# A change to a kernel

A Trainium2 kernel in raw Bass. Each change is traced through the code before it is run; then its result is given, and at the end why.

## The inputs

From the reference program:

~~~python
kernel_name = 'mk_recurrent_d2_jaxref_r8_56ee85'
~~~

The reference program's inputs, by name, type and shape:

~~~text
L0_attn_x: float32 [4, 1024, 128]
L0_attn_Wq: float32 [128, 128]
L0_attn_Wk: float32 [128, 128]
L0_attn_Wv: float32 [128, 128]
L0_attn_Wproj: float32 [128, 128]
L0_attn_lq1: float32 [8]
L0_attn_lk1: float32 [8]
L0_attn_lq2: float32 [8]
L0_attn_lk2: float32 [8]
L0_ffn_w_gate: float32 [352, 128]
L0_ffn_w_up: float32 [352, 128]
L0_ffn_w_down: float32 [128, 352]
L1_attn_Wq: float32 [128, 128]
L1_attn_Wk: float32 [128, 128]
L1_attn_Wv: float32 [128, 128]
L1_attn_Wo: float32 [128, 128]
L1_attn_norm_const: float32 [1, 16, 1, 1]
L1_ffn_wg: float32 [8, 128]
L1_ffn_w1: float32 [8, 256, 128]
L1_ffn_w3: float32 [8, 256, 128]
L1_ffn_w2: float32 [8, 128, 256]
~~~

## The kernel

This version passes the check below. Parts that the changes do not touch are left out, as marked.

~~~python
import math
from contextlib import ExitStack, contextmanager
import numpy as np
import concourse.bass as bass
from concourse import mybir
F32 = mybir.dt.float32
F16 = mybir.dt.float16
U32 = mybir.dt.uint32
ALU = mybir.AluOpType
ACT = mybir.ActivationFunctionType
AX = mybir.AxisListType
ds = bass.ds
P = 128
BATCH, T, C = 4, 1024, 128
TILES = BATCH * T // P
GT = 4
GROUPS = TILES // GT
GN = GT * P
HEADS0 = 8
SUB = 2 * HEADS0
HD = 8
QUADS = 4
PAIRS = QUADS // 2
RB = P // QUADS
# ... lines 25 to 31 left out
EXPERTS, EI = 8, 256
TB = T // P
FIRST, EARLIER = BATCH - 1, BATCH - 2
ROOM = BATCH * TB
PLACES = EXPERTS * (ROOM + 1)
SEEN = (FIRST * 2 * T + EXPERTS * (P - 1)) // P
ROW = C + 2
BODY = 6
TRIO = BODY // 2
BODIES = -(-((BATCH * 2 * T + EXPERTS * (P - 1)) // P) // BODY)
# ... lines 42 to 45 left out
LISTS = (0, HELD * BODY, BODIES * BODY)
# ... lines 47 to 59 left out
def bcast(ap, axis, n):
    wide = ap.unsqueeze(axis)
    shape = list(wide.shape)
    shape[axis] = n
    return wide.broadcast_to(shape)
def once(eng, sem, count):
    if not (isinstance(count, int) and count <= 0):
        eng.wait_ge(sem, count)
# ... lines 68 to 71 left out
        def sb(name, cols, dt=F32):
            return ctx.enter_context(nc.sbuf_tensor(f"{label}_{name}", [P, cols], dt))[:, :]
        def bank(name, banks=1, dt=F32):
            return ctx.enter_context(nc.psum_tensor(f"{label}_{name}", [P, banks * (512 if dt == F32 else 1024)], dt))[:, :]
        def sem(name):
            sems.append(nc.alloc_semaphore(name=f"{label}_{name}"))
            return sems[-1]
# ... lines 79 to 81 left out
def load_x(eng, io, m, b, start=0, end=KB):
    src = io["L0_attn_x"].rearrange("b (t p) c -> b p t c", p=P)[b]
    dst = m.x[:, b * T:(b + 1) * T].rearrange("p (t c) -> p t c", c=C)
    return eng.dma_start(dst[:, start:end], src[:, start:end])
def project_phase(nc, io, m):
# ... lines 87 to 98 stand in the diff
        ps_xt = bank("ps_xt")
        ps_qkv = bank("ps_qkv", 4)
        ps_turn = [bank(f"ps_turn{i}", 1, F16) for i in range(2)]
        FP4 = 6 * P + INNER
        fp4_power, fp4_ratio = sb("fp4_power", FP4), sb("fp4_ratio", FP4)
        fp4_amax, fp4_scale, fp4_inverse = (sb(f"fp4_{n}", FP4 // BLK) for n in ("amax", "scale", "inverse"))
# ... lines 105 to 107 left out
        x_in, fp4_in = [sem(f"x_in{b}") for b in range(1, BATCH)], sem("fp4_in")
        x_first, att_in, rope_in, small_in = [sem(f"x_first{i}") for i in range(2)], sem("att_in"), sem("rope_in"), sem("small_in")
# ... lines 110 to 116 left out
        w_dst = [m.gu_w[:, 0:INNER], m.gu_w[:, INNER:2 * INNER]]
        ps_of = [ps_w, ps_xt, ps_w]
        lam_prod, lam_sum = sb("lam_prod", 2 * HD), sb("lam_sum", 2)
        norm_exp, norm_sig = sb("norm_exp", HEADS1), sb("norm_sig", HEADS1)
        norm_raised, norm_step, lam_step = sem("norm_raised"), sem("norm_step"), sem("lam_step")
# ... lines 122 to 131 stand in the diff
        qk_kept = [sem(f"qk_kept{i}") for i in range(QUADS)]
        qkv4 = ps_qkv.rearrange("p (t c) -> p t c", c=512)
        qk_psum = qkv4[:, :, 0:2 * C].rearrange("p t (h d) -> p t h d", d=HD)
        part = [[x.rearrange("p (h s d) -> p h s d", s=4, d=HD) for x in pair] for pair in parts]
# ... lines 136 to 154 stand in the diff
            g, odd = group
            dst = m.qk[:, ds((g - odd) * (QUADS * T) + q * 2 * T, 2 * T)].rearrange("p (w n) -> p w n", w=2)
            return dst[:, :, odd * GN:(odd + 1) * GN], ps_turn[q % 2].rearrange("p (w n) -> p w n", w=2)
        LAST_GROUP = (GROUPS - 1, (GROUPS - 1) % 2)
# ... lines 159 to 225 stand in the diff
                nc.vector.tensor_reduce(v_sum, value_w, AX.X, ALU.add).then_inc(v_summed, 1)
                dve.wait_ge(v_summed, 1)
                nc.vector.scalar_tensor_tensor(out=value_w, in0=bcast(v_sum, 2, 2 * HD), scalar=-1.0 / (2 * HD), in1=value_w,
                                               op0=ALU.mult, op1=ALU.add).then_inc(v_centred, 1)
# ... lines 230 to 234 left out
            def keep_last(q):
                dve.wait_ge(qk_turned[q], GROUPS)
                dst, turned_qk = qk_home(LAST_GROUP, q)
                nc.vector.tensor_copy(dst, turned_qk).then_inc(qk_kept[q], 1)
            def small_factors():
# ... lines 240 to 244 left out
                nc.vector.reciprocal(norm_sig, norm_exp).then_inc(norm_step, 1)
                dve.wait_ge(lam_step, 1)
                nc.vector.tensor_reduce(lam_sum, lam_prod.rearrange("p (a d) -> p a d", d=HD), AX.X, ALU.add).then_inc(lam_step, 1)
            def after(u):
                if u == -2:
                    centre_values()
                    dve.wait_ge(ident_made, 1)
                    nc.vector.tensor_copy(m.ident16, m.ident).then_inc(ident_made, 1)
# ... lines 253 to 262 stand in the diff
                    keep_last(3)
                    dve.wait_ge(w_turned, 3)
                    for i, (_, r) in enumerate(ICH):
                        ins = nc.vector.tensor_copy(m.down_w[0:r, i * P:(i + 1) * P], ps_of[2][0:r, i * P:(i + 1) * P])
# ... lines 267 to 270 left out
            nc.vector.memset(m.eps_rms, RMS_EPS)
            nc.vector.memset(m.eps_ln, LN_EPS).then_inc(eps_made, 1)
            fp4_buf = fp4_amax, fp4_scale, fp4_inverse, fp4_power
            run(dve, body, after)
        @block.sync
        def _(sp):
            for i in range(2):
                load_x(sp, io, m, 0, i * GT, (i + 1) * GT).then_inc(x_first[i], 16)
# ... lines 279 to 283 left out
            for seq in range(1, BATCH):
                load_x(sp, io, m, seq).then_inc(x_in[seq - 1], 16)
# ... lines 286 to 288 left out
            with sp.Fori(0, GROUPS // 2) as it:
                for half in range(2):
                    sp.wait_ge(normed, 2 * it + half + 1)
                    sp.dma_start(m.xn[:, ds((2 * it + half) * GN, GN)], xn[half]).then_inc(xn_saved[half], 16)
            for half in range(2):
                sp.wait_ge(xn_saved[half], 16 * GROUPS // 2)
# ... lines 295 to 301 stand in the diff
                    nc.gpsimd.tensor_tensor(part[odd][0][:, :, 2:4], bcast(rot_h[0], 2, 2), part[odd][0][:, :, 0:2],
                                            ALU.subtract).then_inc(q_low, 1)
# ... lines 304 to 309 stand in the diff
            nc.gpsimd.affine_select(out=m.ident, in_=m.ident, compare_op=ALU.not_equal, fill=1.0, base=0,
                                    pattern=[[-1, P]], channel_multiplier=1).then_inc(ident_made, 1)
            heads = m.block_mask.rearrange("p (h d) -> p h d", d=HD)
            nc.gpsimd.affine_select(out=heads, in_=heads, compare_op=ALU.is_ge, fill=0.0, base=0,
# ... lines 314 to 317 left out
            run(pool, body)
        @block.scalar
        def _(act):
            def keep(group, q):
# ... lines 322 to 376 stand in the diff
            def after(u):
                if u == GROUPS - 2:
# ... lines 379 to 384 stand in the diff
            def stay_awake(n):
                for _ in range(n):
                    nc.tensor.matmul(ps_w[:, 0:P], m.ident, m.ident, start=True, stop=True)
            def turn_quads(group, quads):
                g, odd = group
                for q in quads:
                    if q >= 2:
                        pe.wait_ge(qk_kept[q - 2], g + 1)
                    else:
                        once(pe, qk_kept[q + 2], g)
                    for w in range(2):
                        for j in range(GT):
# ... lines 397 to 444 stand in the diff
                at = 0
                for src, rows, cols in jobs[j]:
                    ins = nc.tensor.transpose(ps_of[j][0:cols, at:at + rows], src, m.ident[0:rows, 0:rows])
                    at += rows
                ins.then_inc(w_turned, 1)
            pe.wait_ge(ident_made, 1)
            run(pe, body)
def chunk_units():
    units = []
    for qc in range(NQC):
        def seg(j, at=0):
            off = max(0, j * P - qc * QC)
            return j, off, at, QC - off
# ... lines 458 to 465 left out
def fp4_part(nc, dve, part, src, buf, out, floor, steps, count):
    amax, scale, inverse, power = buf
    blocks = src.rearrange("p (b k) -> p b k", k=BLK)
    outb = out.rearrange("p (b k) -> p b k", k=BLK)
    if part == 0:
        return nc.vector.tensor_reduce(amax, blocks, AX.X, ALU.max, apply_absolute_value=True).then_inc(steps[0], 1)
    dve.wait_ge(steps[part - 1], count)
    if part == 1:
        nc.vector.tensor_scalar(scale, amax, -1.0 / 6.0, -floor, ALU.mult, ALU.min).then_inc(steps[6], 1)
        dve.wait_ge(steps[6], count)
        return nc.vector.reciprocal(inverse, scale).then_inc(steps[1], 1)
    if part == 2:
        return nc.vector.scalar_tensor_tensor(out=outb, in0=blocks, scalar=-FP4_SHRINK, in1=bcast(inverse, 2, BLK),
# ... lines 479 to 485 left out
    if part == 5:
        return nc.vector.scalar_tensor_tensor(out=out, in0=power, scalar=FP4_BASE, in1=out, op0=ALU.add,
                                              op1=ALU.subtract).then_inc(steps[5], 1)
    return nc.vector.tensor_tensor(outb, outb, bcast(scale, 2, BLK), ALU.mult)
HEAD_SCALE = 1.0 / (2 * HD * (1.0 - LAMBDA_INIT) ** 2)
def normalise_heads(eng, m, u, rec, y):
    n = T // RB
    by_pair = y.rearrange("p (c w d) -> p c w d", w=PAIRS, d=2 * HD)
    for w in range(PAIRS):
        heads = m.ao[:, u * T + w * n * 2 * HD:u * T + (w + 1) * n * 2 * HD].rearrange("p (c d) -> p c d", d=2 * HD)
        ins = eng.tensor_tensor(by_pair[:, :, w], heads, bcast(rec[:, w * n:(w + 1) * n], 2, 2 * HD), ALU.mult)
    return ins
def attention_phase(nc, io, m):
    with phase(nc, "attend") as (sb, bank, sem), ExitStack() as ctx:
        ITER = BATCH * QUADS // 2
# ... lines 501 to 507 left out
        v_slot = [sb(f"v_slot{i}", KB * QUADS * RB) for i in range(2)]
# ... lines 509 to 512 left out
        xq, xq_t = sb("xq", GN), sb("xq_t", GN)
        x_buf = [sb(f"xq_{n}", GN // BLK) for n in ("amax", "scale", "inverse")] + [sb("xq_power", GN)]
        th, h, hq = sb("gate_tanh", INNER), sb("hidden", INNER), sb("hq", INNER)
        h_buf = [sb(f"hq_{n}", INNER // BLK) for n in ("amax", "scale", "inverse")] + [sb("hq_power", INNER)]
        hq_t = sb("hq_t", 3 * P)
        ty = sb("down_tanh", P)
        AO, NH = 2 * KB * RB, 2 * KB * RB // (2 * HD)
# ... lines 520 to 539 left out
        xq_made, x_turned, xt_kept, gate_made, up_made, th_made, u_made, h_made = (sem(n) for n in (
            "xq_made", "x_turned", "xt_kept", "gate_made", "up_made", "th_made", "u_made", "h_made"))
        hq_made, h_turned, h_kept, down_made, ty_made, g_made = (
            sem(n) for n in ("hq_made", "h_turned", "h_kept", "down_made", "ty_made", "g_made"))
        v4 = [x.rearrange("p (j s d) -> p j s d", s=QUADS, d=RB) for x in v_slot]
        GATE, HIDDEN, DOWN, CHUNK = 3, 7, 9, 11
        PERIOD = STEPS // GT
# ... lines 547 to 556 left out
        def at_tile(n, step, tick):
            i, rest = divmod(n - 4 * step - tick, 4 * PERIOD)
            return i if rest == 0 and 0 <= i < GT else None
        def run(eng, place):
            def body(it, first=False):
                for n in range(TICKS):
                    place(it, n)
                    if not first and n + TICKS <= LATE:
                        place(it - 1, n + TICKS)
            body(0, True)
            with eng.Fori(1, ITER - 1) as it:
                body(it)
            body(ITER - 1)
# ... lines 570 to 573 left out
        def _(sp):
# ... lines 575 to 578 left out
            def clear(a):
                sp.dma_start(blank[ds(a, 1)].rearrange("a p r c -> (a p) r c"), bcast(zeros, 1, BLANK)).then_inc(slots_blank, 16)
            sp.wait_ge(zero_made, 1)
            with sp.Fori(1, ITER - 1) as it:
                for slot in range(2):
                    sp.wait_ge(s_made[NU - 1][1], 2 * it + slot + 1)
                    sp.dma_start(qk_slot[slot], m.qk[:, ds((2 * it + slot + 2) * 2 * T, 2 * T)]).then_inc(qk_staged[slot], 16)
# ... lines 586 to 591 left out
        def _(pool):
            def stage_v(it, slot):
                src = m.v[:, ds(it * AO, AO)].rearrange("p (j h d) -> p j h d", h=QUADS, d=2 * HD)
                dst = v4[slot][:, :, :, 0:2 * HD]
                if slot == 0:
                    nc.gpsimd.tensor_copy(dst, src).then_inc(v_staged[slot], 1)
                else:
                    by = bcast(bcast(m.lam, 1, QUADS), 1, KB).broadcast_to([P, KB, QUADS, 2 * HD])
                    nc.gpsimd.tensor_tensor(dst, src, by, ALU.mult).then_inc(v_staged[slot], 1)
            def mask(it, k):
                slot, u = divmod(k, NU)
                for pair in range(2):
                    pool.wait_ge(exp_made[u][pair], 2 * it + slot + 1)
                    pool.sem_inc(mask_go, 1)
                    for _, _, at, _ in UNITS[u][1]:
                        edge = probs(k, pair)[:, :, at:at + P]
# ... lines 608 to 610 left out
            def square_heads(it):
                once(pool, head_var_made, it)
                pool.wait_ge(o_joined[NQC - 1], it + 1)
                ao = m.ao[:, ds(it * AO, AO)]
                nc.gpsimd.tensor_tensor(head_sq, ao, ao, ALU.mult).then_inc(head_squared, 1)
            def quad(it, slot, last=False, heads_of=None):
                for u, (qc, segs) in enumerate(UNITS):
                    k = slot * NU + u
                    if u == 3 and not last:
                        once(pool, pv_made[NU - 1], 2 * it + slot)
# ... lines 621 to 647 left out
        def _(act):
            def exp(it, k, pair):
# ... lines 650 to 657 left out
                nc.scalar.activation(probs(k, pair)[:, :, 0:width], scores[:, :, 0:width], ACT.Exp,
                                     scale=HD ** -0.5).then_inc(exp_made[u][pair], 1)
            def first_heads_dev(n):
                act.wait_ge(head_var_made, 2)
                once(act, first_rec_made, n)
                nc.scalar.activation(first_dev, m.head_var[:, 0:2 * NH], ACT.Sqrt, bias=m.eps_head[:, 0:1],
                                     scale=HEAD_SCALE).then_inc(first_dev_made, 1)
            def place(it, n):
                k, tick = divmod(n, 4)
                if (i := at_tile(n, GATE, 0)) is not None:
                    act.wait_ge(gate_made, 4 * it + i + 1)
                    nc.scalar.activation(th, buffer("gate", i)[:, 0:INNER], ACT.Tanh, scale=0.5).then_inc(th_made, 1)
                if k < STEPS and tick in (1, 3):
                    exp(it, k, tick // 2)
                if (i := at_tile(n, DOWN + 1, 0)) is not None:
                    act.wait_ge(down_made, 4 * it + i + 1)
                    nc.scalar.activation(ty, ps_f[:, 0:P], ACT.Tanh, scale=0.25).then_inc(ty_made, 1)
# ... lines 675 to 678 left out
        def _(dve):
            def divide_o(it, slot, qc):
                maps = o_t[qc].rearrange("p (c d) -> p c d", d=RB)
                dve.wait_ge(o_kept[qc], 2 * it + slot + 1)
                nc.vector.reciprocal(rden, maps[:, :, 2 * HD]).then_inc(den_made[qc], 1)
                dve.wait_ge(den_made[qc], 2 * it + slot + 1)
                dst = (o_scaled[qc].rearrange("p (c d) -> p c d", d=2 * HD) if slot == 0 else maps[:, :, 0:2 * HD])
                nc.vector.tensor_tensor(dst, maps[:, :, 0:2 * HD], bcast(rden, 2, 2 * HD), ALU.mult).then_inc(o_divided[qc], 1)
# ... lines 687 to 695 left out
            def place(it, n):
# ... lines 697 to 702 left out
                if n == 1:
                    dve.wait_ge(x_turned, it + 1)
                    once(dve, up_made, 4 * it)
                    nc.vector.tensor_copy(xq_t, (ps_f if isinstance(it, int) and it == 0 else buffer("x", 0))[:, 0:GN]).then_inc(xt_kept, 1)
# ... lines 707 to 731 left out
                for part, (step, tick) in enumerate(((6, 3), (7, 0), (8, 0), (11, 3), (12, 0), (16, 3), (18, 0))):
                    if n == 4 * step + tick and not (isinstance(it, int) and it == ITER - 1):
                        if part == 2:
                            dve.wait_ge(x_turned, it + 1)
                        round_x(it + 1, part)
                if isinstance(it, int) and it == ITER - 1 and n == FIRST_REC:
                    dve.wait_ge(first_dev_made, 1)
                    nc.vector.reciprocal(first_rec, first_dev).then_inc(first_rec_made, 1)
                if n == LATE:
# ... lines 741 to 744 left out
                    nc.vector.tensor_reduce(m.head_var[:, ds(it * NH, NH)], head_sq.rearrange("p (n d) -> p n d", d=2 * HD),
                                            AX.X, ALU.add).then_inc(head_var_made, 1)
            for part in range(FP4_PARTS):
                round_x(0, part)
            nc.vector.tensor_scalar(m.lam, m.lam_exp[:, 1:2], m.lam_exp[:, 0:1], -LAMBDA_INIT, ALU.subtract, ALU.add).then_inc(lam_made, 1)
# ... lines 750 to 753 left out
        def _(pe):
# ... lines 755 to 766 left out
            def turn_x(it):
                pe.wait_ge(xq_made, it + 1)
                if isinstance(it, int) and it == 0:
                    dst = ps_f
                else:
                    wait_free(it, "x", 0)
                    dst = buffer("x", 0)
                for i in range(GT):
                    ins = nc.tensor.transpose(dst[:, i * P:(i + 1) * P], xq[:, i * P:(i + 1) * P], m.ident)
                ins.then_inc(x_turned, 1)
            def scores(it, k, pair):
# ... lines 778 to 784 left out
                dst = buffer("scores", k, pair)
# ... lines 786 to 872 left out
def linear_stage(nc, io, m, sb, bank, sem):
    HT = 2
    QKV = TB // HT
    NH = TB * HEADS0
# ... lines 877 to 879 left out
    stats, moments, sdev, rstd, shift, pad = (sb(n, c) for n, c in (
# ... lines 881 to 887 left out
    warm = sb("tanh_loaded", 1)
# ... lines 889 to 893 left out
    before, earlier = sb("tokens_before", P), sb("parts_before", PARTS_OF * PARTS_OF)
# ... lines 895 to 907 left out
    after = sb("next_expert", BODIES, U32)
# ... lines 909 to 914 left out
    stat_made, mom_made, sdev_made, rstd_made, shift_made = (sem(n) for n in (
        "stat_made", "mom_made", "sdev_made", "rstd_made", "shift_made"))
    normed, x_turned, xt_kept = ([sem(f"{n}{h}") for h in range(2)] for n in ("normed", "x_turned", "xt_kept"))
# ... lines 918 to 927 left out
    scattered = [sem(f"scattered{u}") for u in range(BATCH)]
    qkv_made, qk_squared, v_kept, nsum_made, nroot_made, nrec_made, qk_normed = (
# ... lines 930 to 934 left out
    half = lambda h: range(h * TB // 2, (h + 1) * TB // 2)
# ... lines 936 to 948 left out
    def sync(sp):
# ... lines 950 to 953 left out
        for u in range(BATCH):
            for h in range(2):
                sp.wait_ge(normed[h], u + 1)
            once(sp, end_normed, u)
            once(sp, row_copied, 16 * u)
            sp.dma_start(rows[1][:, u * TB:(u + 1) * TB, 0:C],
                         rows[0][:, u * TB:(u + 1) * TB, 0:C]).then_inc(row_copied, 16)
    def vector(dve):
        def head_rstd(u):
            dve.wait_ge(hdev_made, 1)
            at = slice(u * NH, (u + 1) * NH)
            nc.vector.reciprocal(hrstd[:, at], hdev[:, at]).then_inc(hrstd_made, 1)
# ... lines 966 to 975 left out
        def first_stat():
# ... lines 977 to 987 left out
            ins.then_inc(stat_made, 1)
            dve.wait_ge(stat_made, 1)
# ... lines 990 to 992 left out
            ins.then_inc(mom_made, 1)
        def stat(u):
# ... lines 995 to 997 left out
            ins.then_inc(stat_made, 1)
            dve.wait_ge(stat_made, u + 1)
# ... lines 1000 to 1002 left out
            ins.then_inc(mom_made, 1)
        def norm_terms(u):
            dve.wait_ge(sdev_made, u + 1)
            once(dve, normed[1], u)
            nc.vector.reciprocal(rstd, sdev).then_inc(rstd_made, 1)
            dve.wait_ge(rstd_made, u + 1)
            nc.vector.scalar_tensor_tensor(out=shift, in0=moments.rearrange("p (t k) -> p t k", k=2)[:, :, 0], scalar=-1.0,
                                           in1=rstd, op0=ALU.mult, op1=ALU.mult).then_inc(shift_made, 1)
# ... lines 1011 to 1039 left out
        def norm_sums(u, part):
            dve.wait_ge(qk_squared[part], u + 1)
            nc.vector.tensor_reduce(nsum, qk_sq.rearrange("p (n d) -> p n d", d=HD), AX.X, ALU.add).then_inc(nsum_made[part], 1)
        def norm_qk(u, part):
            dve.wait_ge(nroot_made[part], u + 1)
            nc.vector.reciprocal(nrec, nroot).then_inc(nrec_made[part], 1)
# ... lines 1046 to 1048 left out
            dve.wait_ge(v_kept[part], u + 1)
            dst = qk_tile[:, part * HT:(part + 1) * HT].rearrange("p t (h d) -> p t h d", d=HD)
            nc.vector.scalar_tensor_tensor(out=dst, in0=bcast(nrec.rearrange("p (t h) -> p t h", t=HT), 3, HD), scalar=1e12,
                                           in1=bank_pair(part)[:, :, 0:2 * C].rearrange("p t (h d) -> p t h d", d=HD),
                                           op0=ALU.min, op1=ALU.mult).then_inc(qk_normed[part], 1)
# ... lines 1054 to 1067 left out
        def hold(n):
            nc.vector.tensor_tensor(held[n], reached, start, ALU.subtract).then_inc(counted, 1)
# ... lines 1070 to 1072 left out
        def count_first():
            tiles = until[:, EXPERTS:2 * EXPERTS]
# ... lines 1075 to 1085 left out
        square = lambda x, V: x[:, 0:V * V].rearrange("p (a b) -> p a b", b=V)
        def lead_parts(g):
            S = PARTS if g else 1
            V, B = S * EXPERTS, min(S + 1, PARTS) * EXPERTS
# ... lines 1090 to 1096 left out
        def end_parts(g):
            V = PARTS_OF if g else EXPERTS
            nc.vector.tensor_tensor(jump[:, 0:V], jump[:, 0:V], n_tiles[:, 0:V], ALU.subtract)
            next(nc.vector.tensor_reduce(end[:, 0:V], square(lead[g], V), AX.X, ALU.add), g, 4)
        def code_tiles(g):
            V = PARTS_OF if g else EXPERTS
# ... lines 1103 to 1113 left out
        def place_tiles(g):
            at, width = slice(LISTS[g], LISTS[g + 1]), LISTS[g + 1] - LISTS[g]
# ... lines 1116 to 1119 left out
            nc.vector.tensor_scalar(off, off, ROUND_MAGIC, ROUND_MAGIC, ALU.add, ALU.subtract).then_inc(tile_offs, 1)
# ... lines 1121 to 1130 left out
        def spell_words(g):
            lo, hi = LISTS[g] // BODY, LISTS[g + 1] // BODY
            at = slice(LISTS[g], LISTS[g + 1])
# ... lines 1134 to 1274 left out
    def scalar(act):
        def dev(u):
            act.wait_ge(mom_made, u + 1)
            nc.scalar.activation(sdev, moments.rearrange("p (t k) -> p t k", k=2)[:, :, 1], ACT.Sqrt,
                                 bias=m.eps_ln[:, 0:1]).then_inc(sdev_made, 1)
        def norm(u):
            act.wait_ge(shift_made, u + 1)
            for h in range(2 if u else 1):
                for j in half(h)[:TB if h == 0 else TB // 2 - SHARE]:
                    ins = nc.scalar.activation(token(u * TB + j), m.x[:, u * T + j * P:u * T + (j + 1) * P], ACT.Identity,
                                               bias=shift[:, j:j + 1], scale=rstd[:, j:j + 1])
# ... lines 1286 to 1312 left out
        nc.scalar.activation(hdev, m.head_var, ACT.Sqrt, bias=m.eps_head[:, 0:1],
                             scale=HEAD_SCALE).then_inc(hdev_made, 1)
# ... lines 1315 to 1345 left out
    def tensor(pe):
        def stay_awake(n):
            for _ in range(n):
                nc.tensor.matmul(ps_f[:, 512:512 + P], m.ident, m.ident, start=True, stop=True)
# ... lines 1350 to 1470 left out
def expert_stage(nc, io, out, m, L, sb, bank, sem):
    SB, APART = BODY, 2
# ... lines 1473 to 1478 left out
    x_in = m.x_pairs
# ... lines 1480 to 1494 left out
    x_turned = [sem(f"x_turned{i}") for i in range(SB)]
    xt_kept, w_kept, h_made, silu_made, a_made, y_made, y_kept = (
        sem(n) for n in (
            "xt_kept", "w_kept", "h_made", "silu_made", "a_made", "y_made", "y_kept"))
    goal_kept, goal_set, y_sent = ([sem(f"{n}{i}") for i in range(2)] for n in ("goal_kept", "goal_set", "y_sent"))
    res_made = [sem(f"res_made{k}") for k in range(HANDS)]
    y_loaded, summed, ty_made, scaled, stored = (
# ... lines 1502 to 1680 left out
    def scalar(act, last):
# ... lines 1682 to 1687 left out
        def share_out(b, i):
            act.wait_ge(x_loaded[i], 16 * TRIO * (b + 1))
            once(act, weight_made[i], b)
            nc.scalar.activation(share[i], x_in[i].rearrange("p (j c) -> p j c", c=ROW)[:, :, C + 1], ACT.Tanh,
                                 scale=0.5).then_inc(share_made[i], 1)
# ... lines 1693 to 1818 left out
        def sb(name, cols, dt=F32, ctx=ctx):
            return ctx.enter_context(nc.sbuf_tensor(name, [P, cols], dt))[:, :]
# ... lines 1821 to 1823 left out
        m.x, m.xn, m.v = (sb(n, BATCH * T) for n in ("x", "xn_all", "v_all"))
# ... lines 1825 to 1828 left out
        m.eps_ln, m.eps_rms, m.eps_head = sb("eps_ln", 1), sb("eps_rms", 1), sb("eps_head", 1)
# ... lines 1830 to 1883 left out
~~~

## The check

Each version is built for the chip and then run in the instruction-level simulator with its race detector on. The run must end, and the outputs must be finite and agree with the reference within bounds. A version can fail by a data race, a semaphore race, a deadlock, NaN or inf, wrong values, a read of memory that it has not written, or a refusal by the build. The simulator fills memory that was never written with NaN and refuses most reads of bytes that still belong to an earlier tile.

## Change 1, to the kernel above

~~~diff
--- before.py
+++ after.py
@@ -87,12 +87,12 @@
     with phase(nc, "project") as (sb, bank, sem), ExitStack() as ctx:
         HQK = 2 * SUB
         stats, moments = sb("stats", GT * 6), sb("moments", GT * 2)
-        sdev, rstd, pad = sb("sdev", GT), sb("rstd", GT), sb("pad", 1)
+        sdev, rstd, pad, warm = sb("sdev", GT), sb("rstd", GT), sb("pad", 1), sb("root_loaded", 1)
         xn = [sb(f"xn{i}", GN) for i in range(2)]
         xn_t = [sb(f"xn_t{i}", GN) for i in range(2)]
         sq = sb("qk_square", GT * HQK * HD)
         ssum, sroot, rrms = sb("qk_sum", GT * HQK), sb("qk_root", GT * HQK), sb("qk_rrms", GT * HQK)
-        qkn = sb("qk_normed", GT * HQK * HD)
+        cos_n, sin_n = sb("cos_normed", GT * HQK * HD // 2), sb("sin_normed", GT * HQK * HD // 2)
         qcos, qsin = sb("qk_cos", GT * HQK * HD), sb("qk_sin", GT * HQK * HD)
         rot = [sb(f"rotated_{n}", GT * SUB * HD) for n in "qk"]
         parts = [[sb(f"parts_{n}{i}", GT * SUB * RB, F16) for n in "qk"] for i in range(2)]
@@ -122,10 +122,10 @@
         normed, x_turned, xt_kept = sem("normed"), sem("x_turned"), sem("xt_kept")
         xn_saved = [sem(f"xn_saved{i}") for i in range(2)]
         stat_made, mom_made, sdev_made, rstd_made = (sem(n) for n in ("stat_made", "mom_made", "sdev_made", "rstd_made"))
-        squared = sem("squared")
-        qkv_made, v_kept, half_normed = ([sem(f"{n}{h}") for h in range(2)] for n in ("qkv_made", "v_kept", "half_normed"))
-        summed, rooted, rrms_made = (sem(n) for n in ("summed", "rooted", "rrms_made"))
-        turned = sem("turned")
+        squared = [sem(f"squared{h}") for h in range(2)]
+        qkv_made, v_kept, half_turned = ([sem(f"{n}{h}") for h in range(2)] for n in ("qkv_made", "v_kept", "half_turned"))
+        cos_made, sin_made = ([sem(f"{n}{h}") for h in range(2)] for n in ("cos_made", "sin_made"))
+        summed, rooted, rrms_made = ([sem(f"{n}{h}") for h in range(2)] for n in ("summed", "rooted", "rrms_made"))
         rotated = [sem(f"rotated_{n}") for n in "qk"]
         q_high, k_high, q_low, k_low = (sem(n) for n in ("q_high", "k_high", "q_low", "k_low"))
         qk_turned = [sem(f"qk_turned{i}") for i in range(QUADS)]
@@ -136,19 +136,23 @@
         rot_h = [x.rearrange("p (h d) -> p h d", d=HD) for x in rot]
         def rope(half, at):
             r = m.rope[:, half * GT * HD:(half + 1) * GT * HD].rearrange("p (t k) -> p t k", k=HD)
-            return bcast(r[:, :, at:at + HD // 2], 2, 2 * HQK)
-        def halves(x):
-            return x.rearrange("p (t n d) -> p t n d", t=GT, d=HD // 2)
+            return bcast(r[:, :, at:at + HD // 2], 2, HQK)
+        half = lambda h: slice(h * GT // 2, (h + 1) * GT // 2)
+        by_head = lambda x: x.rearrange("p (t n) -> p t n", t=GT)
+        per_head = lambda x: x.rearrange("p (t n d) -> p t n d", t=GT, d=HD // 2)
+        def of_half(x, h):
+            n = x.shape[1] // 2
+            return x[:, h * n:(h + 1) * n]
         def run(eng, body, after=lambda u: None):
             def turn(u, odd, inner=False):
-                body(*[(u + d, (odd + d) % 2) if inner or 0 <= u + d < GROUPS else None for d in (2, 1, 0, -1)])
+                body(*[(u + d, (odd + d) % 2) if inner or 0 <= u + d < GROUPS else None for d in (2, 1, 0)])
             for u in range(-2, 1):
                 turn(u, u % 2)
                 after(u)
             with eng.Fori(0, GROUPS // 2 - 2) as it:
                 turn(2 * it + 1, 1, True)
                 turn(2 * it + 2, 0, True)
-            for u in range(GROUPS - 3, GROUPS + 1):
+            for u in range(GROUPS - 3, GROUPS):
                 turn(u, u % 2)
                 after(u)
         def qk_home(group, q):
@@ -159,67 +163,76 @@
         block = ctx.enter_context(nc.Block())
         @block.vector
         def _(dve):
-            def body(a, b, c, d):
-                if c:
-                    g, odd = c
-                    if isinstance(g, int) and g == 0:
-                        dve.wait_ge(rope_in, 16)
-                    dve.wait_ge(half_normed[1], g + 1)
-                    nc.vector.tensor_tensor(halves(qcos), halves(qkn), rope(odd, 0), ALU.mult)
-                    nc.vector.tensor_tensor(halves(qsin), halves(qkn), rope(odd, HD // 2), ALU.mult).then_inc(turned, 1)
-                if a:
-                    g, odd = a
-                    once(dve, normed, g)
-                    if isinstance(g, int) and g < 2:
-                        dve.wait_ge(x_first[g], 16)
-                    if isinstance(g, int) and g == 2:
-                        for seq in range(1, BATCH):
-                            dve.wait_ge(x_in[seq - 1], 16)
-                    for j in range(GT):
-                        ins = nc.vector.bn_stats(stats[:, 6 * j:6 * j + 6], m.x[:, ds(g * GN + j * P, P)])
-                    ins.then_inc(stat_made, 1)
-                    dve.wait_ge(stat_made, g + 1)
-                    nc.vector.memset(pad, 0.0)
-                    for j in range(GT):
-                        ins = nc.vector.bn_aggr(moments[:, 2 * j:2 * j + 2], stats[:, 6 * j:6 * j + 6])
-                    ins.then_inc(mom_made, 1)
-                if c:
-                    g, odd = c
-                    dve.wait_ge(turned, g + 1)
-                    once(dve, k_low, g)
-                    cs = qcos.rearrange("p (t w h s d) -> p t w h s d", t=GT, w=2, s=2, d=HD // 2)
-                    sn = qsin.rearrange("p (t w h s d) -> p t w h s d", t=GT, w=2, s=2, d=HD // 2)
-                    for w in range(2):
-                        r = rot[w].rearrange("p (t h s d) -> p t h s d", t=GT, s=2, d=HD // 2)
-                        nc.vector.tensor_tensor(r[:, :, :, 0], cs[:, :, w, :, 0], sn[:, :, w, :, 1], ALU.add)
-                        nc.vector.tensor_tensor(r[:, :, :, 1], cs[:, :, w, :, 1], sn[:, :, w, :, 0],
-                                                ALU.subtract).then_inc(rotated[w], 1)
-                if a:
-                    g, odd = a
-                    dve.wait_ge(sdev_made, g + 1)
-                    nc.vector.reciprocal(rstd, sdev).then_inc(rstd_made, 1)
-                    dve.wait_ge(rstd_made, g + 1)
-                    once(dve, xn_saved[odd], (g - odd) * 8)
-                    once(dve, x_turned, g - 1)
-                    for j in range(GT):
-                        ins = nc.vector.tensor_scalar(xn[odd][:, j * P:(j + 1) * P], m.x[:, ds(g * GN + j * P, P)],
-                                                      moments[:, 2 * j:2 * j + 1], rstd[:, j:j + 1], ALU.subtract, ALU.mult)
-                    ins.then_inc(normed, 1)
+            def body(a, b, c):
                 if b:
                     g, odd = b
-                    dve.wait_ge(squared, 2 * g + 2)
-                    nc.vector.tensor_reduce(ssum, sq.rearrange("p (n d) -> p n d", d=HD), AX.X, ALU.add).then_inc(summed, 1)
+                    for h in range(2):
+                        dve.wait_ge(squared[h], g + 1)
+                        nc.vector.tensor_reduce(of_half(ssum, h), of_half(sq, h).rearrange("p (n d) -> p n d", d=HD), AX.X,
+                                                ALU.add).then_inc(summed[h], 1)
+                    unit_lengths(b, 0)
+                if a:
+                    statistics(a)
+                if b:
+                    unit_lengths(b, 1)
+                if a:
+                    normalise(a)
                 if b:
                     g, odd = b
-                    dve.wait_ge(rooted, g + 1)
-                    nc.vector.reciprocal(rrms, sroot).then_inc(rrms_made, 1)
-                    dve.wait_ge(rrms_made, g + 1)
                     for h in range(2):
-                        dve.wait_ge(v_kept[h], g + 1)
-                        tiles = slice(h * GT // 2, (h + 1) * GT // 2)
-                        ins = nc.vector.tensor_tensor(qkn.rearrange("p (t h d) -> p t h d", t=GT, d=HD)[:, tiles], qk_psum[:, tiles],
-                                                      bcast(rrms.rearrange("p (t h) -> p t h", t=GT)[:, tiles], 3, HD), ALU.mult)
-                        ins.then_inc(half_normed[h], 1)
+                        turn_half(b, h)
+                    add_halves(b)
+            def unit_lengths(group, h):
+                dve.wait_ge(rooted[h], group[0] + 1)
+                nc.vector.reciprocal(of_half(rrms, h), of_half(sroot, h)).then_inc(rrms_made[h], 1)
+            def statistics(group):
+                g, odd = group
+                once(dve, normed, g)
+                if isinstance(g, int) and g < 2:
+                    dve.wait_ge(x_first[g], 16)
+                if isinstance(g, int) and g == 2:
+                    for seq in range(1, BATCH):
+                        dve.wait_ge(x_in[seq - 1], 16)
+                for j in range(GT):
+                    ins = nc.vector.bn_stats(stats[:, 6 * j:6 * j + 6], m.x[:, ds(g * GN + j * P, P)])
+                ins.then_inc(stat_made, 1)
+                dve.wait_ge(stat_made, g + 1)
+                nc.vector.memset(pad, 0.0)
+                for j in range(GT):
+                    ins = nc.vector.bn_aggr(moments[:, 2 * j:2 * j + 2], stats[:, 6 * j:6 * j + 6])
+                ins.then_inc(mom_made, 1)
+            def normalise(group):
+                g, odd = group
+                dve.wait_ge(sdev_made, g + 1)
+                nc.vector.reciprocal(rstd, sdev).then_inc(rstd_made, 1)
+                dve.wait_ge(rstd_made, g + 1)
+                once(dve, xn_saved[odd], (g - odd) * 8)
+                once(dve, x_turned, g - 1)
+                for j in range(GT):
+                    ins = nc.vector.tensor_scalar(xn[odd][:, j * P:(j + 1) * P], m.x[:, ds(g * GN + j * P, P)],
+                                                  moments[:, 2 * j:2 * j + 1], rstd[:, j:j + 1], ALU.subtract, ALU.mult)
+                ins.then_inc(normed, 1)
+            def turn_half(group, h):
+                g, odd = group
+                by_pair = lambda x: of_half(x, h).rearrange("p (t n s d) -> p t n s d", t=GT // 2, s=2, d=HD // 2)
+                numbers = qk_psum[:, half(h)].rearrange("p t n (s d) -> p t n s d", s=2)
+                dve.wait_ge(cos_made[h], g + 1)
+                nc.vector.tensor_tensor(by_pair(qcos), numbers, bcast(per_head(cos_n)[:, half(h)], 3, 2), ALU.mult)
+                dve.wait_ge(sin_made[h], g + 1)
+                nc.vector.tensor_tensor(by_pair(qsin), numbers, bcast(per_head(sin_n)[:, half(h)], 3, 2),
+                                        ALU.mult).then_inc(half_turned[h], 1)
+            def add_halves(group):
+                g, odd = group
+                for h in range(2):
+                    dve.wait_ge(half_turned[h], g + 1)
+                once(dve, k_low, g)
+                cs = qcos.rearrange("p (t w h s d) -> p t w h s d", t=GT, w=2, s=2, d=HD // 2)
+                sn = qsin.rearrange("p (t w h s d) -> p t w h s d", t=GT, w=2, s=2, d=HD // 2)
+                for w in range(2):
+                    r = rot[w].rearrange("p (t h s d) -> p t h s d", t=GT, s=2, d=HD // 2)
+                    nc.vector.tensor_tensor(r[:, :, :, 0], cs[:, :, w, :, 0], sn[:, :, w, :, 1], ALU.add)
+                    nc.vector.tensor_tensor(r[:, :, :, 1], cs[:, :, w, :, 1], sn[:, :, w, :, 0],
+                                            ALU.subtract).then_inc(rotated[w], 1)
             def centre_values():
                 value_w = m.att_w[:, 2 * P:3 * P].rearrange("p (h d) -> p h d", d=2 * HD)
                 dve.wait_ge(att_in, 16)
@@ -253,10 +266,10 @@
                 if u == -1:
                     dve.wait_ge(fp4_in, 16 * 7)
                     round_weights(0, 3)
-                if u == GROUPS - 1:
+                if u == GROUPS - 2:
                     round_weights(3, FP4_PARTS)
                     small_factors()
-                if u == GROUPS:
+                if u == GROUPS - 1:
                     keep_last(1)
                     dve.wait_ge(w_turned, 2)
                     nc.vector.tensor_copy(w_dst[1], ps_of[1][:, 0:INNER]).then_inc(w_kept[1], 1)
@@ -295,7 +308,7 @@
             sp.wait_ge(small_in, 16 * 5)
         @block.gpsimd
         def _(pool):
-            def body(a, b, c, d):
+            def body(a, b, c):
                 if c:
                     g, odd = c
                     pool.wait_ge(q_high, g + 1)
@@ -304,6 +317,18 @@
                     pool.wait_ge(k_high, g + 1)
                     nc.gpsimd.tensor_tensor(part[odd][1][:, :, 1::2], bcast(rot_h[1], 2, 2), part[odd][1][:, :, 0::2],
                                             ALU.subtract).then_inc(k_low, 1)
+                if b:
+                    g, odd = b
+                    if isinstance(g, int) and g == 0:
+                        pool.wait_ge(rope_in, 16)
+                    for h in range(2):
+                        pool.wait_ge(rrms_made[h], g + 1)
+                        once(pool, half_turned[h], g)
+                        lengths = bcast(by_head(rrms)[:, half(h)], 3, HD // 2)
+                        nc.gpsimd.tensor_tensor(per_head(cos_n)[:, half(h)], rope(odd, 0)[:, half(h)], lengths,
+                                                ALU.mult).then_inc(cos_made[h], 1)
+                        nc.gpsimd.tensor_tensor(per_head(sin_n)[:, half(h)], rope(odd, HD // 2)[:, half(h)], lengths,
+                                                ALU.mult).then_inc(sin_made[h], 1)
             nc.gpsimd.memset(m.ident, 0.0).then_inc(const_made, 1)
             nc.gpsimd.memset(m.block_mask, 1.0).then_inc(const_made, 1)
             pool.wait_ge(const_made, 2)
@@ -322,55 +347,64 @@
                 act.wait_ge(qk_turned[q], group[0] + 1)
                 dst, turned_qk = qk_home(group, q)
                 nc.scalar.activation(dst, turned_qk, ACT.Copy).then_inc(qk_kept[q], 1)
-            def body(a, b, c, d):
+            def square(group, h):
+                g, odd = group
+                act.wait_ge(qkv_made[h], g + 1)
+                nc.scalar.activation(sq.rearrange("p (t c) -> p t c", t=GT)[:, half(h)], qkv4[:, half(h), 0:2 * C],
+                                     ACT.Square).then_inc(squared[h], 1)
+            def keep_v(group, h):
+                g, odd = group
+                dst = m.v[:, ds((g - odd) * (T // 2), T)].rearrange("p (w t d) -> p t w d", w=PAIRS, d=C // PAIRS)
+                nc.scalar.activation(dst[:, odd * GT + h * GT // 2:odd * GT + (h + 1) * GT // 2],
+                                     qkv4[:, half(h), 2 * C:3 * C].rearrange("p t (w d) -> p t w d", d=C // PAIRS),
+                                     ACT.Copy).then_inc(v_kept[h], 1)
+            def root(group, h):
+                act.wait_ge(summed[h], group[0] + 1)
+                nc.scalar.activation(of_half(sroot, h), of_half(ssum, h), ACT.Sqrt, bias=m.eps_rms[:, 0:1],
+                                     scale=1.0 / HD).then_inc(rooted[h], 1)
+            def body(a, b, c):
+                if b:
+                    square(b, 0)
+                    keep_v(b, 0)
+                if c:
+                    g, odd = c
+                    act.wait_ge(rotated[0], g + 1)
+                    nc.scalar.activation(part[odd][0][:, :, 0:2], bcast(rot_h[0], 2, 2), ACT.Copy).then_inc(q_high, 1)
+                if b:
+                    square(b, 1)
+                    root(b, 0)
+                if c:
+                    g, odd = c
+                    act.wait_ge(rotated[1], g + 1)
+                    nc.scalar.activation(part[odd][1][:, :, 0::2], bcast(rot_h[1], 2, 2), ACT.Copy).then_inc(k_high, 1)
+                if b:
+                    root(b, 1)
+                    keep_v(b, 1)
                 if a:
                     g, odd = a
                     act.wait_ge(mom_made, g + 1)
                     nc.scalar.activation(sdev, moments.rearrange("p (t k) -> p t k", k=2)[:, :, 1], ACT.Sqrt,
                                          bias=m.eps_ln[:, 0:1]).then_inc(sdev_made, 1)
-                if b:
-                    g, odd = b
-                    for h in range(2):
-                        act.wait_ge(qkv_made[h], g + 1)
-                        tiles = slice(h * GT // 2, (h + 1) * GT // 2)
-                        nc.scalar.activation(sq.rearrange("p (t c) -> p t c", t=GT)[:, tiles], qkv4[:, tiles, 0:2 * C],
-                                             ACT.Square).then_inc(squared, 1)
-                        dst = m.v[:, ds((g - odd) * (T // 2), T)].rearrange("p (w t d) -> p t w d", w=PAIRS, d=C // PAIRS)
-                        nc.scalar.activation(dst[:, odd * GT + h * GT // 2:odd * GT + (h + 1) * GT // 2],
-                                             qkv4[:, tiles, 2 * C:3 * C].rearrange("p t (w d) -> p t w d", d=C // PAIRS),
-                                             ACT.Copy).then_inc(v_kept[h], 1)
-                if c:
-                    g, odd = c
-                    act.wait_ge(rotated[0], g + 1)
-                    nc.scalar.activation(part[odd][0][:, :, 0:2], bcast(rot_h[0], 2, 2), ACT.Copy).then_inc(q_high, 1)
-                if b:
-                    g, odd = b
-                    act.wait_ge(summed, g + 1)
-                    nc.scalar.activation(sroot, ssum, ACT.Sqrt, bias=m.eps_rms[:, 0:1], scale=1.0 / HD).then_inc(rooted, 1)
-                if c:
-                    g, odd = c
-                    act.wait_ge(rotated[1], g + 1)
-                    nc.scalar.activation(part[odd][1][:, :, 0::2], bcast(rot_h[1], 2, 2), ACT.Copy).then_inc(k_high, 1)
-                if d and not c:
-                    keep(d, 0)
+                if c and not b:
+                    keep(c, 0)
                     act.wait_ge(w_turned, 1)
                     nc.scalar.activation(w_dst[0], ps_of[0][:, 0:INNER], ACT.Copy).then_inc(w_kept[0], 1)
-                    keep(d, 2)
+                    keep(c, 2)
                     act.wait_ge(norm_step, 2)
                     nc.scalar.activation(m.norm_div, norm_sig, ACT.Exp, scale=-math.log(T))
                     act.wait_ge(lam_step, 2)
                     nc.scalar.activation(m.lam_exp, lam_sum, ACT.Exp)
                     return
-                if d:
+                if c:
                     for q in range(2):
-                        keep(d, q)
+                        keep(c, q)
                 if a:
                     g, odd = a
                     act.wait_ge(x_turned, g + 1)
                     nc.scalar.activation(xn_t[odd], ps_xt, ACT.Copy).then_inc(xt_kept, 1)
-                if d:
+                if c:
                     for q in range(2, QUADS):
-                        keep(d, q)
+                        keep(c, q)
             act.dma_start(m.att_w, io["att_w_laid"]).then_inc(att_in, 16)
             act.dma_start(m.rope.rearrange("p (t k) -> p t k", k=HD),
                           io["rope"].rearrange("(t p) k -> p t k", p=P)).then_inc(rope_in, 16)
@@ -379,6 +413,7 @@
                     act.wait_ge(small_in, 16 * 5)
                     nc.scalar.activation(norm_exp, m.norm_in, ACT.Exp, scale=-1.0).then_inc(norm_raised, 1)
             act.wait_ge(eps_made, 1)
+            nc.scalar.activation(warm, m.eps_ln, ACT.Sqrt)
             run(act, body, after)
         @block.tensor
         def _(pe):
@@ -397,48 +432,48 @@
                             src = parts[odd][w][:, j * SUB * RB + q * P:j * SUB * RB + (q + 1) * P]
                             ins = nc.tensor.transpose(ps_turn[q % 2][:, w * GN + j * P:w * GN + (j + 1) * P], src, m.ident16)
                     ins.then_inc(qk_turned[q], 1)
-            def body(a, b, c, d):
+            def body(a, b, c):
                 if b:
                     g, odd = b
                     if isinstance(g, int) and g == 0:
                         pe.wait_ge(v_centred, 1)
                     pe.wait_ge(xt_kept, g + 1)
                     for h in range(2):
-                        once(pe, half_normed[h], g)
+                        once(pe, half_turned[h], g)
                         once(pe, v_kept[h], g)
                         for j in range(h * GT // 2, (h + 1) * GT // 2):
                             ins = nc.tensor.matmul(qkv4[:, j, 0:3 * C], xn_t[odd][:, j * P:(j + 1) * P],
                                                    m.att_w[:, 0:3 * C], start=True, stop=True)
                         ins.then_inc(qkv_made[h], 1)
-                if d:
-                    g, odd = d
+                if c:
+                    g, odd = c
+                    if b:
+                        stay_awake(6)
                     if isinstance(g, int) and g == 0:
                         pe.wait_ge(ident_made, 2)
                     pe.wait_ge(q_low, g + 1)
                     pe.wait_ge(k_low, g + 1)
-                    turn_quads(d, range(2))
+                    turn_quads(c, range(2))
                 if a:
                     g, odd = a
-                    if d and b:
-                        stay_awake(3)
                     pe.wait_ge(normed, g + 1)
                     once(pe, xt_kept, g)
                     for j in range(GT):
                         ins = nc.tensor.transpose(ps_xt[:, j * P:(j + 1) * P], xn[odd][:, j * P:(j + 1) * P], m.ident)
                     ins.then_inc(x_turned, 1)
-                if d and not c:
+                if c and not b:
                     pe.wait_ge(fp4_step[7], 1)
                     turn_weights(0)
                     turn_weights(1)
-                if d:
+                if c:
                     if a:
-                        stay_awake(6)
-                    turn_quads(d, range(2, QUADS))
-                    if c and not a:
+                        stay_awake(3)
+                    turn_quads(c, range(2, QUADS))
+                    if b and not a:
                         stay_awake(8)
                 elif b:
                     stay_awake(12)
-                if d and not c:
+                if c and not b:
                     pe.wait_ge(w_kept[0], 1)
                     turn_weights(2)
             def turn_weights(j):
~~~

### Trace

1. Hunks in order.
   - Setup: `warm` [P,1] is added. `qkn` (1024 columns) is replaced by `cos_n` and `sin_n` (512 each).
   - Semaphores: `squared`, `summed`, `rooted` and `rrms_made` become pairs. `half_turned`, `cos_made` and `sin_made` replace `half_normed` and `turned`.
   - Helpers: `rope` broadcasts over HQK. `half`, `by_head`, `per_head` and `of_half` are new.
   - `run`: three roles (u+2, u+1, u) instead of four, with the tail ending at GROUPS-1.
   - Vector: new order, rotation straight from `qk_psum`. `after` moves one trip earlier.
   - Pool: multiplies rope by `rrms`.
   - Scalar: `square`, `keep_v` and `root` by half, `keep(c, ...)`, and one `Sqrt` into `warm`.
   - Tensor: `half_turned` guards `qkv4`; the turns of c move into c's own trip.

2. Trips. TILES = 32, so GROUPS = 8. The head runs u = -2, -1, 0. `Fori(0, 2)` gives u = 1, 2, 3, 4, and the tail runs 5, 6, 7. Role a gets 0..7 at u = -2..5, b gets 0..7 at u = -1..6, and c gets 0..7 at u = 0..7. Each group passes once per role, and parity is (odd + d) % 2, so the last c is (7, 1), which equals `LAST_GROUP`.

3. Space. `qkn` took 4096 bytes per partition; the two new buffers take 4096, and `warm` adds 4. The printed semaphores grow from 11 to 18, against the 256 on the core, of which some are reserved. The total in use is not printed, but the growth is small.

4. Shapes. GT = 4, HQK = 32, HD = 8. `rope(odd, 0)[:, half(h)]` is [P,2,32,4], `by_head(rrms)[:, half(h)]` widened on axis 3 is [P,2,32,4], and `per_head(cos_n)[:, half(h)]` is [P,2,32,4]. All are in SBUF, so the Pool operands are legal. In `turn_half`, the three operands are [P,2,32,2,4], four free dimensions. Is that too many for a two-input Vector instruction? The Trainium skill (DVE scalar operands page) describes the `s3s3d3_tt` layout as three 3-D patterns. The output half is contiguous and collapses to one run. The PSUM input is (t step 512, 256 contiguous). The cosine input is t step 128 and n step 4 with 32 values, so t and n join into 64 of step 4, then s of step 0, then d. That is three dimensions. It fits once adjacent dimensions are joined; the builder's joining is not printed, so some doubt remains.

5. Values. Formerly (x·r)·cos, now x·(r·cos). Broadcasting on s uses one cosine quadruple for both halves of a head, as the old `2 * HQK` broadcast did. `cs` and `sn` are read with the same signs in `add_halves`. Results differ only by rounding.

6. Can the reordered body deadlock? Take u = 2: a=4, b=3, c=2.
   - PE: b needs `xt_kept` 4 and `half_turned` 3, both from trip 1.
   - ACT: `square(3,0)`, `keep_v(3,0)`, then `rotated[0]` 3, made by DVE's `add_halves(2)` in trip 1. Then `square(3,1)`, and `root(3,0)` on `summed[0]` 4.
   - DVE gives `summed[h]` after `squared[h]`, and ACT issues both squares before either root. No circle.
   - ACT then makes `k_high`, `root(3,1)`, `keep_v(3,1)`, and sdev on `mom_made` 5. DVE reaches `statistics(4)` after `rooted[0]`, which is already met.
   - Pool: `q_high` and `k_high` 3 come, then `rrms_made` 4 yields cosines. DVE's `cos_made` wait follows `normalise`, so it closes. `once(dve, k_low, g)` with g = 3 needs c=2's Pool work, issued earlier in this trip.
   - PE transposes c after `q_low` and `k_low`; ACT keeps quads 0 and 1, takes `x_turned` 5, then keeps 2 and 3, in PE's order.

7. First trips. At u = -2 only a=0 runs; `v_centred` and the second `ident_made` increment come from `after(-2)`. At u = -1, Pool takes `rope_in` 16 before its first rope read; no other printed rotation code reads rope. `cos_n` and `sin_n` are written under `cos_made[h]` and `sin_made[h]` before `turn_half` reads them. `warm` reads `m.eps_ln` after `eps_made` 1, which rides on that memset.

8. Last trips. At u = 6 there is no a. `after(6)` does the final weight rounding and `small_factors`; ACT's `after(6)` raises `norm_raised`. At u = 7 PE turns quads 0 and 1, waits for `fp4_step[7]`, turns weights 0 and 1, then quads 2 and 3 against `qk_kept[0]` and `qk_kept[1]` at 8. ACT supplies the first with `keep(c, 0)`, DVE the second with `keep_last(1)`. `keep(c, 2)` and `keep_last(3)` follow, and `w_kept[0]` admits the last weight turn. `norm_step` and `lam_step` are supplied by `after(6)`, before ACT's tail needs them. It closes.

9. Reuse of buffers.
   - `sq` half h: `square(g+1,h)` follows `root(g,h)`, which waited on `summed[h]`.
   - `ssum`: DVE waited on `rooted`. `rrms`: DVE waited on both `cos_made` and `sin_made` before the next reciprocal.
   - `cos_n` and `sin_n`: `once(pool, half_turned[h], g)`, and that increment sits on the sine product behind the cosine one in DVE's strict FIFO.
   - `parts[odd]`: group g-2 was fully turned before ACT's `keep(g-2, 3)`, in an earlier trip.
   - `rot`: `k_low` g, behind `q_low` on Pool, with `q_high` and `k_high` before them.
   - `qkv4` overwrite: `half_turned[h]` and `v_kept[h]` cover all readers, the squares being earlier in the same chain.

10. PSUM banks. `qkv4[:, j]` is one bank, holding q, k and v. The old Vector read waited on `v_kept[h]`; `turn_half` does not. Can ACT's `keep_v(b, h)` read the bank together with DVE? For h=0, `keep_v(b,0)` precedes `root(b,0)` on ACT's FIFO, and `cos_made[0]` descends from `rooted[0]`. For h=1, `keep_v(b,1)` follows `root(b,1)`. With an a, sdev follows `keep_v(b,1)` and `normalise(a)` waits on `sdev_made` before `turn_half`, so it is ordered.

11. At u = 6, b=7 has no a. `turn_half(7,1)` descends only from `rooted[1]`; `keep_v(7,1)` is unordered with it over banks 2 and 3. Both are reads, so no bytes are at risk, but the Trainium skill (PSUM page) says two engines reading one bank and quadrant at once collide. By time: `keep_v` of 256 elements starts right behind the root and takes about 186 + 213 = 400 ns by the ScalarE page. DVE must first do a reciprocal, Pool two 256-element products for h=1, then DVE the h=1 turn. The overlap is unlikely in time, though no wait forbids it. Only a detector that treats unordered reads of one bank as a conflict would object.

12. Weighing. No deadlock, unwritten read or wrong value was found. The riskiest access is the Vector read of banks 2 and 3 at u = 6 beside `keep_v(7,1)`. In trips with an a it is closed by `dve.wait_ge(sdev_made, g + 1)`; at u = 6 only by both being reads and by timing. The five-dimensional operands are the second risk. The forecast is a pass, with a bank conflict as the main alternative.

Verdict before the run: it passes the check (chance of passing: 62 in 100).

### Result

The version failed with a data race.

~~~text
PsumBankConflict: PSUM bank conflict (core 0): DVE READ(project_ps_qkv) and the earlier Activation READ(project_ps_qkv) both use PSUM bank 3, partitions 0-31, and nothing orders them: the earlier instruction is Activation instruction #105 and engine DVE is only synchronized with Activation instructions through #104.
Prior Instruction I-803 : ACT Activation out=[dt.float32@v_all_set+3456:[[4096, 128], [64, 2], [512, 2], [1, 64]]] in=[dt.float32@project_ps_qkv_set+1280:[[2048, 128], [512, 2], [1, 128]], 0, 1, 0] func=ActivationFunctionType.Copy  update:S[project_v_kept1]++1
Current Instruction I-387 : DVE TensorTensor wait:S[project_cos_made1]>=8 out=[dt.float32@project_qk_cos_set+512:[[1024, 128], [1, 512]]] in=[dt.float32@project_ps_qkv_set+1024:[[2048, 128], [512, 2], [1, 256]], dt.float32@project_cos_normed_set+256:[[512, 128], [4, 64], [0, 2], [1, 4]]] op=AluOpType.mult 
~~~

## Trying a fix

Step 11 found it: DVE's I-387 is `turn_half(7,1)`, waiting on `project_cos_made1` at 8, and Activation #105 is `keep_v(7,1)`, raising `project_v_kept1`; synchronization stops at #104. The dropped `v_kept[h]` wait must return before the first `qk_psum` read.

~~~diff
--- before.py
+++ after.py
@@ -217,4 +217,5 @@
                 by_pair = lambda x: of_half(x, h).rearrange("p (t n s d) -> p t n s d", t=GT // 2, s=2, d=HD // 2)
                 numbers = qk_psum[:, half(h)].rearrange("p t n (s d) -> p t n s d", s=2)
+                dve.wait_ge(v_kept[h], g + 1)
                 dve.wait_ge(cos_made[h], g + 1)
                 nc.vector.tensor_tensor(by_pair(qcos), numbers, bcast(per_head(cos_n)[:, half(h)], 3, 2), ALU.mult)
~~~

The wait puts both products of `turn_half` behind the value copy of the same group and half, with or without an a. `keep_v` needs nothing from that group's `turn_half`, so no circle forms; the next `v_kept[h]` increment follows PE's wait on `half_turned[h]`, so the count is safe. No space or semaphore is added. The remaining risk is a fault at u = 7 or later that the early stop hid, which seems small. Chance of passing: 86 in 100.

The patched version passed the check.

The run confirms that the returned wait orders the pair in the simulator; the patched version was not run on a chip. The patch cures the fault. For h = 0, and in every trip with an a, the order already held, so the wait adds an order only for the h = 1 products at u = 6; the rest of the change stays. "must return" is too strong: `keep_v(b, 1)` placed before `root(b, 1)` on ACT would, by the printed code, order the pair too; that was not run.

## Why change 1 failed

The deciding rule is on the Trainium skill's PSUM page: two engines on one bank and quadrant need an order, reads against reads included. Before the change, `dve.wait_ge(v_kept[h], g + 1)` before the old Vector read of `qk_psum` gave it in every trip. That page measured wrong read data and status 1004 when such reads overlap, so a chip is exposed; whether these two overlap in time was not run.

The trace in hindsight. Step 11 found the exact pair and then let it go: "Both are reads, so no bytes are at risk" and "The overlap is unlikely in time, though no wait forbids it." The PSUM page it cites says that ScalarE-read with VectorE-read collides and that colliding readers mostly get wrong data, so the first phrase is false. A race check asks for an order, which an estimate of nanoseconds does not give. Step 12 repeated this as a pass. Step 11 also counts two Pool products before the h = 1 turn, but the first Vector read waits only on `cos_made[1]`, which the cosine product raises. Its "Only a detector" is false too, since a chip raises the error when the two reads overlap.

Step 10 had seen that the wait was gone. With `if a:` around both `statistics` and `normalise`, and `keep_v(b, 1)` after `root(b, 1)`, the printed code already settled the trip without an a.

Step 3's count of semaphores holds. Step 4's doubt closed: the message shows the output and both inputs within three free dimensions.

To carry over. When a change removes a wait between two engines using one bank and quadrant of PSUM, find a semaphore path that orders them in the trips where a pipeline role is absent too; treat read against read as a conflict and accept no timing estimate.
